# A change to a kernel

A Trainium2 kernel in raw Bass. Each change is traced through the code before it is run; then its result is given, and at the end why.

## The inputs

The reference program's inputs, by name, type and shape:

~~~text
x: float32 [16, 128, 256]
ctx_1024: float32 [16, 128, 256]
L0_attn_Wqkv: float32 [768, 256]
L0_attn_bqkv: float32 [768]
L0_attn_gq: float32 [256]
L0_attn_gk: float32 [256]
L0_attn_Wout: float32 [256, 256]
L0_attn_bout: float32 [256]
L0_attn_gout: float32 [256]
L0_xattn_Wq: float32 [256, 256]
L0_xattn_Wk: float32 [256, 256]
L0_xattn_Wv: float32 [256, 256]
L0_xattn_Wproj: float32 [256, 256]
L0_ffn_attention_mask: float32 [4, 1, 1024, 1024]
L0_ffn_position_ids: int32 [4, 1024]
L0_ffn_router_w: float32 [256, 1]
L0_ffn_router_b: float32 [1]
L0_ffn_wq: float32 [256, 256]
L0_ffn_wk: float32 [256, 256]
L0_ffn_wv: float32 [256, 256]
L0_ffn_wo: float32 [256, 256]
L0_ffn_w1: float32 [256, 1024]
L0_ffn_w2: float32 [1024, 256]
L0_ffn_ln1: float32 [256]
L0_ffn_ln2: float32 [256]
L1_attn_w_qkv: float32 [256, 768]
L1_attn_b_qkv: float32 [768]
L1_attn_w_proj: float32 [256, 256]
L1_attn_b_proj: float32 [256]
L1_xattn_Wq: float32 [256, 256]
L1_xattn_Wk: float32 [256, 256]
L1_xattn_Wv: float32 [256, 256]
L1_xattn_Wo: float32 [256, 256]
L1_xattn_bo: float32 [256]
L1_ffn_router_w: float32 [16, 256]
L1_ffn_bias: float32 [16]
L1_ffn_gate_w: float32 [16, 256, 256]
L1_ffn_up_w: float32 [16, 256, 256]
L1_ffn_down_w: float32 [16, 256, 256]
L1_ffn_sh_gate_w: float32 [256, 512]
L1_ffn_sh_up_w: float32 [256, 512]
L1_ffn_sh_down_w: float32 [512, 256]
~~~

## The kernel

This version passes the check below. Parts that the changes do not touch are left out, as marked.

~~~python
from contextlib import ExitStack
import numpy as np
import concourse.bass as bass
from concourse import mybir
from concourse.alu_op_type import AluOpType as ALU
F32 = mybir.dt.float32
F32R = mybir.dt.float32r
BF16 = mybir.dt.bfloat16
I32 = mybir.dt.int32
ACT = mybir.ActivationFunctionType
AX = mybir.AxisListType
P = 128
B = 16
D = 256
KC = D // P
H = 16
# ... lines 17 to 22 left out
NW = P + HH
# ... lines 24 to 27 left out
S = SEL * TSEQ
F0 = 1024
FC = F0 // P
XW = D + 2
E = 16
# ... lines 33 to 39 left out
NY = 2
SR, YR, UR = 8, 4, 8
GROUPS, TOPG, TOPK = 4, 2, 4
EPG = E // GROUPS
MOE_SCALE = 2.5
RMS_EPS = 1.1920929e-07
LIN_EPS = 1e-06
FFN_EPS = 1e-06
LN_EPS = 1e-05
NEG = -1e30
FAR = -3e38
BIG = 3e38
MAGIC = 1.5 * 2.0 ** 23
PI = float(np.pi)
def layout(*fields):
    at, where = 0, {}
    for name, width in fields:
        where[name] = slice(at, at + width)
        at += width
    return where, at
# ... lines 60 to 66 stand in the diff
SPARSE, N_SPARSE = layout(("tri", P), ("ones", P), ("slotno", NSLOT), ("thr", TMAX), ("upto", E * E))
def constants():
    c = np.zeros((P, N_CONST), np.float32)
    p = np.arange(P)[:, None]
    j = np.arange(P)[None, :]
    c[:, CONST["ident"]] = p == j
    c[:, CONST["causal"]] = np.where(j <= p, 0.0, NEG)
    c[:, CONST["before"]] = j < p
    c[:, CONST["blocks"]] = p // HD == j // HD
    c[:, CONST["heads"]] = p // HD == np.arange(HH)[None, :]
    c[:, CONST["quads"]] = p // HD % QH == np.arange(QH)[None, :]
    c[:, CONST["pairs"]] = p // HD % 2 == np.arange(2)[None, :]
    inv = (1.0 / np.float32(10000.0) ** (np.arange(0, HD, 2, dtype=np.float32) / HD)).astype(np.float32)
    angle = np.arange(P, dtype=np.float32)[:, None] * inv[None, :]
    c[:, CONST["cos"]] = np.tile(np.repeat(np.cos(angle), 2, axis=1), (1, H))
    sine = np.stack([-np.sin(angle), np.sin(angle)], axis=-1).reshape(P, HD)
    c[:, CONST["sin"]] = np.tile(sine, (1, H))
    c[:, CONST["slots"]] = j
    c[:, CONST["seqslot"]] = (np.arange(B) % TSEQ)[None, :] * SEL
    c[:S, CONST["apart"]] = np.where(p[:S] // SEL == j[:, :S] // SEL, 0.0, FAR)
    c[:, CONST["invfreq"]] = inv
    c[:, CONST["key"]] = E - np.arange(E)
    c[:, CONST["half"]] = -0.5
    c[:, CONST["ln_eps"]] = LN_EPS
    c[:, CONST["rms_eps"]] = RMS_EPS
# ... lines 92 to 115 left out
class Turn:
    def __init__(self, b, p, half):
        self.b, self.p, self.half = b, p, half
        self.peeled = isinstance(b, int)
def turn(b):
    return Turn(b, b % 2, b // 2)
class Step:
    def __init__(self, sem, n, round=0, turns=B, tiles=0):
        self.sem, self.n, self.round, self.turns, self.tiles = sem, n, round, turns, tiles
    def again(self, round):
        return Step(self.sem, self.n, round, self.turns, self.tiles)
    def at(self, t, k, back=0):
# ... lines 128 to 132 left out
def wait(eng, step, t, k, back=0):
    if t.peeled and t.b + step.turns * step.round < back:
        return
    eng.wait_ge(step.sem, step.at(t, k, back))
def wait_end(eng, step):
    eng.wait_ge(step.sem, step.end())
def pipelined(eng, stages, start=0, stop=B, peel=0):
    deepest = max(lag for _, lag in stages)
    first = start + max(deepest + deepest % 2 + 2, peel)
    def iteration(i):
        for stage, lag in stages:
            if start <= i - lag < stop:
                stage(turn(i - lag))
    for i in range(start, first):
        iteration(i)
    with eng.Fori(first // 2, stop // 2) as j:
        for u in (0, 1):
            for stage, lag in stages:
                b = u - lag
                stage(Turn(2 * j + b, b % 2, j + b // 2))
    for i in range(stop, stop + deepest):
        iteration(i)
class Slot:
    def __init__(self, b, r, j):
        self.b, self.r, self.j = b, r, j
        self.p = r % 2
        self.peeled = isinstance(b, int)
    def ring(self, n, back=0):
        return (self.r - back) % n
    def lap(self, n, back=0):
# ... lines 163 to 177 left out
def chained(eng, rounds):
    deepest = max(lag for _, lag in rounds[0])
    total = B * len(rounds)
    for i in range(total + deepest):
        for k, (_, lag) in enumerate(rounds[0]):
            b = i - lag
            if 0 <= b < total and rounds[b // B][k][0] is not None:
                rounds[b // B][k][0](turn(b % B))
def build(nc, a):
    out = a["out"]
    with ExitStack() as ctx:
        def sb(name, shape, dt=F32):
            return ctx.enter_context(nc.sbuf_tensor(name, shape, dt))
        def sem(name):
            return ctx.enter_context(nc.semaphore(name))
        def step(name, n, turns=B, tiles=0):
            return Step(sem(name), n, 0, turns, tiles)
        bank = [ctx.enter_context(nc.psum_tensor(f"bank{i}", [P, 512], F32)) for i in range(8)]
        X = sb("X", [P, B, XW])
        const = sb("const", [P, N_CONST])
# ... lines 198 to 205 left out
        bn = [sb(f"bn{i}", [P, 6]) for i in range(2)]
        mv = [sb(f"mv{i}", [P, 2]) for i in range(2)]
# ... lines 208 to 210 left out
        def c(name, n=P):
            return const[0:n, CONST[name]]
        def row(name, n=P):
            return rows[0:n, ROWS[name]]
        ident = c("ident")
        ARENA, PLAIN, LATE = 42248, 14600, 14600
        with nc.sbuf_tensor("arena", [P, ARENA], F32) as arena:
# ... lines 218 to 220 left out
        class Carve:
            def __init__(self, at):
                self.at = at
            def __call__(self, *shape):
                n = int(np.prod(shape))
                self.at += self.at % 2
                view = arena[:, self.at:self.at + n]
                self.at += n
                assert self.at <= ARENA, self.at
                if len(shape) == 2:
                    view = view.rearrange("p (a b) -> p a b", b=shape[1])
                if len(shape) == 3:
                    view = view.rearrange("p (a b c) -> p a b c", b=shape[1], c=shape[2])
                return view
        A = Carve(0)
        a_w = A(KC, 3 * D)
        a_wout = A(KC, D)
        a_cos = A(2 * D)
# ... lines 239 to 247 stand in the diff
        a_kv = [A(KC, NW) for _ in range(2)]
        a_fT = [A(KC, P) for _ in range(2)]
        a_den = [A(KC, HH) for _ in range(2)]
        a_rden = [A(KC, HH) for _ in range(2)]
# ... lines 252 to 259 stand in the diff
        b_wp = A(KC, D)
        b_A = A(KC, D)
        b_B = A(KC, D)
        b_qT = [A(KC, P) for _ in range(2)]
        b_v = [A(D) for _ in range(2)]
        b_s = [A(P) for _ in range(2)]
        b_nmax = [A(1) for _ in range(2)]
        b_p = [A(P) for _ in range(2)]
        b_sum = [A(1) for _ in range(2)]
        b_rsum = [A(1) for _ in range(2)]
        b_pT = [A(P) for _ in range(2)]
        c_wqkv = A(KC, 3 * D)
        c_wo = A(KC, D)
        c_w1 = A(KC, F0)
        c_w2 = A(FC, D)
        c_mask = A(4, P)
        c_posi = A(4)
        c_rw = A(KC, P)
# ... lines 278 to 280 left out
        A = Carve(0)
# ... lines 282 to 305 left out
        A = Carve(weights_end)
# ... lines 307 to 313 left out
        A = Carve(0)
# ... lines 315 to 329 left out
        A = Carve(max(A.at, 13954))
# ... lines 331 to 333 left out
        A = Carve(PLAIN)
# ... lines 335 to 339 left out
        A = Carve(0)
# ... lines 341 to 356 left out
        A = Carve(B * KC * P)
        s_x = [A(GW) for _ in range(SR)]
        s_y = [A(D) for _ in range(YR)]
        A = Carve(0)
        t_bn, t_mv = A(B, 6), A(B, 2)
        t_std, t_rstd, t_off, t_shift = A(B), A(B), A(B), A(B)
        A = Carve(LATE)
# ... lines 364 to 386 left out
        l_fc = sem("l_fc")
        l_w = [sem("l_w_early"), sem("l_w_late")]
        l_sc = [sem(f"l_sc{i}") for i in range(3)]
        l_hs = [sem("l_hs0"), sem("l_hs1")]
        l_sx = [sem(f"l_sx{i}") for i in range(SR)]
        l_sy = [sem(f"l_sy{i}") for i in range(YR)]
        s_out = sem("s_out")
        t_add, t_bns, t_var, t_pow, t_neg, t_out = (sem(f"t_{name}") for name in ("add", "bns", "var", "pow", "neg", "out"))
        a_tab = sem("a_tab")
        copied = step("copied", 1)
        turned = step("turned", 1)
        xt_done = step("xt_done", 1)
        stats = step("stats", 2)
        rstd = step("rstd", 2)
        normed = step("normed", 1)
        a_qkp = step("a_qkp", 1)
        a_vp = step("a_vp", 1)
# ... lines 404 to 410 stand in the diff
        a_relu = step("a_relu", 2)
        a_kvp = step("a_kvp", 1)
        a_fTp = step("a_fTp", 1)
        a_kvm = step("a_kvm", 2)
        a_fTc = step("a_fTc", 1)
        a_nd = step("a_nd", 1)
        a_div = step("a_div", 3)
        a_atp = step("a_atp", 1)
        a_atc = step("a_atc", 1)
# ... lines 420 to 426 stand in the diff
        b_qp = step("b_qp", 1)
        b_vp = step("b_vp", 1)
        b_qc = step("b_qc", 1)
        b_vc = step("b_vc", 1)
        b_sp = step("b_sp", 1)
        b_max = step("b_max", 1)
        b_exp = step("b_exp", 1)
        b_pTp = step("b_pTp", 1)
        b_pTc = step("b_pTc", 2)
        b_yp = step("b_yp", 1)
        b_y = step("b_y", 1)
        c_prep = sem("c_prep")
        c_wp = step("c_wp", 1)
        c_wc = step("c_wc", 1)
        c_cnt = step("c_cnt", 4)
        c_kept = step("c_kept", 1)
        c_hot = step("c_hot", 1)
# ... lines 444 to 511 left out
        A_, B_, D_, E_, C_ = range(5)
# ... lines 513 to 517 left out
        def hold(eng):
            eng.sem_inc(held, 1)
        @block.sync
        def _(sp):
# ... lines 522 to 524 left out
            def load_ctx_b(t):
                if not t.peeled or t.b >= 2:
# ... lines 527 to 531 left out
            def load_ctx_e(t):
                vp = d_vp.again(1)
                if not t.peeled or t.b >= 2:
# ... lines 535 to 538 left out
            load_x(turn(0))
            load_x(turn(1))
            sp.dma_start(const[:], a["const"]).then_inc(l_const, 16)
            load_x(turn(2))
            sp.dma_start(X[:, :, 0:D], a["x"].rearrange("b p d -> p b d")).then_inc(l_x, 16)
            load_x(turn(3))
# ... lines 545 to 548 left out
            load_x(turn(4))
            sp.dma_start(c_wqkv, a["c_wqkv"]).then_inc(l_cw, 16)
            sp.dma_start(c_wo, a["c_wo"]).then_inc(l_cw, 16)
            load_x(turn(5))
            sp.dma_start(c_w1, a["c_w1"]).then_inc(l_cw, 16)
            load_x(turn(6))
            sp.dma_start(c_w2, a["c_w2"]).then_inc(l_cw, 16)
            load_x(turn(7))
# ... lines 557 to 563 left out
            load_ctx_b(turn(0))
            load_ctx_b(turn(1))
# ... lines 566 to 580 left out
            for b in range(5):
                load_ctx_e(turn(b))
            wait_end(sp, d_op.again(0))
            sp.wait_ge(l_fill, 16 * 4)
            for b in range(5, B):
                load_ctx_e(turn(b))
# ... lines 587 to 591 left out
            for b in range(B):
                wait(sp, h_yc, turn(b), 1)
# ... lines 594 to 596 left out
            def load_slot(t):
                if not t.peeled or t.b >= SR:
# ... lines 599 to 601 left out
                load_slot(Slot(i, i, 0))
            wait_end(sp, q_dp)
            for i in range(YR):
                sp.wait_ge(l_sy[i], 16 * ((NSLOT + YR - 1 - i) // YR))
            token_rows = ys[0:NY * B * P, :].rearrange("(b p f) d -> p b f d", p=P, f=NY)
            for i in range(SR):
                sp.dma_start(t_y[:, 2 * i:2 * i + 2], token_rows[:, 2 * i:2 * i + 2]).then_inc(l_sx[i], 16)
            for b in range(B):
                sp.wait_ge(t_out, b + 1)
                sp.dma_start(out[b], t_y[:, b, 1, :]).then_inc(s_out, 16)
            sp.wait_ge(s_out, 16 * B)
        @block.gpsimd
        def _(pool):
            def copy_x(round, before):
                step_ = copied.again(XT[round])
                def stage(t):
                    wait(pool, c_normed if before == C_ else normed.again(before), t, 1)
                    wait(pool, turned.again(XT[round]), t, 1, back=2)
# ... lines 620 to 626 stand in the diff
                    pool.tensor_tensor(lr[t.p][:, 0:1], mv[t.p][:, 1:2], c("ln_eps"), ALU.add).then_inc(rs.sem, 1)
                    wait(pool, rs, t, 1)
                    pool.tensor_tensor(lr[t.p][:, 1:2], lr[t.p][:, 0:1], c("half")[:, 0:1], ALU.pow).then_inc(rs.sem, 1)
                return stage
            pool.wait_ge(l_const, 16)
            def a_swap_(t):
                wait(pool, a_qkb, t, 1)
                wait(pool, a_rope, t, 1, back=2)
                q = a_qk[t.p].rearrange("p (n two) -> p n two", two=2)
                s_ = a_sin.rearrange("p (n two) -> p n two", two=2)
                o = a_sw[t.p].rearrange("p (n two) -> p n two", two=2)
                if t.peeled and t.b == 0:
                    pool.wait_ge(a_tab, 6)
                pool.tensor_tensor(o[:, :, 0], q[:, :, 1], s_[:, :, 0], ALU.mult).then_inc(a_swap.sem, 1)
                pool.tensor_tensor(o[:, :, 1], q[:, :, 0], s_[:, :, 1], ALU.mult).then_inc(a_swap.sem, 1)
            def a_turn_(t):
# ... lines 643 to 661 stand in the diff
                pool.tensor_copy(c_counts[:, t.b, :], c_small[t.p]).then_inc(c_kept.sem, 1)
            pipelined(pool, [(copy_x(C_, B_), 0), (c_kept_, 4)])
            for k in (0, 2):
                if k:
                    for g in range(TILES):
                        for r in range(NQ):
                            pool.wait_ge(d_max.sem, d_max.tile(g, 2 * r + 2))
                            v = c_S[g][0:S, QH * r:QH * (r + 1), :]
                            pool.tensor_tensor(v, v, c_mx[g][0:S, QH * r:QH * (r + 1)].unsqueeze(2)
                                               .to_broadcast([S, QH, S]), ALU.subtract).then_inc(c_sub, 1)
                for g in range(TILES):
                    pool.wait_ge(c_act, stage_at(0 if k == 0 else 5, g))
                    pool.tensor_scalar(c_st[g][0:S, 1 + k:2 + k], c_st[g][0:S, k:k + 1], FFN_EPS, None,
                                       ALU.add).then_inc(c_pool, 1)
                    pool.wait_ge(c_pool, 2 * (k // 2 * TILES + g) + 1)
                    pool.tensor_tensor(c_st[g][0:S, 4 + k:5 + k], c_st[g][0:S, 1 + k:2 + k], c("half", S)[:, 0:1],
                                       ALU.pow).then_inc(c_pool, 1)
            def c_power_(t):
                wait(pool, c_stats, t, 2)
                wait(pool, c_normed, t, 1, back=2)
                pool.tensor_tensor(c_lr[t.p][:, 0:1], c_mv[t.p][:, 1:2], c("ln_eps"), ALU.add).then_inc(c_rstd.sem, 1)
                wait(pool, c_rstd, t, 1)
                pool.tensor_tensor(c_lr[t.p][:, 1:2], c_lr[t.p][:, 0:1], c("half")[:, 0:1], ALU.pow)\
                    .then_inc(c_rstd.sem, 1)
            def c_final_(t):
                wait(pool, c_rstd, t, 2)
                pool.tensor_scalar(X[:, t.b, 0:D], cy[t.p], c_mv[t.p][:, 0:1], c_lr[t.p][:, 1:2],
                                   ALU.subtract, ALU.mult).then_inc(c_normed.sem, 1)
            rounds = []
            for n, round in enumerate((D_, E_)):
# ... lines 692 to 698 left out
                def d_xb_(t, n=n, round=round):
                    wait(pool, c_normed if n == 0 else normed.again(D_), t, 1)
                    wait(pool, d_y.again(n), t, 1, back=2)
                    hold(pool)
                    pool.tensor_tensor(d_xb[t.p], X[:, t.b, 0:D], row("bproj" if n == 0 else "bo"),
                                       ALU.add).then_inc(d_xbc.sem, 1)
                rounds.append([(copy_x(round, C_ if n == 0 else D_), 2), (c_power_ if n == 0 else None, 1),
                               (c_final_ if n == 0 else None, 1), (d_xb_, 5), (d_kx_, 3), (ln_power(round), 6)])
            chained(pool, rounds)
            wait(pool, f_tp, turn(0), 1)
# ... lines 709 to 714 left out
            for b in range(B):
# ... lines 716 to 722 left out
                wait(pool, f_stg, turn(b), 1)
                pool.wait_ge(f_tail.sem, 3 + 2 * (b + 1))
                for k in range(TOPK):
                    pool.indirect_dma_start(grid, bass.IndirectOffsetOnAxis(ap=f_to[:, b, k:k + 1], axis=0),
                                            f_sg[i][:, k, :], None).then_inc(l_sc[i], 16)
            def q_scatter_(t):
                half = t.b % NY
                if t.b >= NY:
                    pool.wait_ge(l_sy[t.ring(YR, NY)], 16 * (t.lap(YR, NY) + 1))
                wait(pool, q_yc, t, 1)
                hold(pool)
                number = s_x[t.ring(SR)].bitcast(I32)[:, D + 1 + half:D + 2 + half]
                pool.indirect_dma_start(ys, bass.IndirectOffsetOnAxis(ap=number, axis=0), s_y[t.ring(YR)], None,
                                        compute_op=ALU.add).then_inc(l_sy[t.ring(YR)], 16)
            for i in range(2):
                pool.wait_ge(l_hs[i], 16 * (B // 2))
            for i in range(NSLOT):
                q_scatter_(Slot(i, i, 0))
            for b in range(0, B, 2):
                pair = slice(b, b + 2)
                pool.wait_ge(t_var, b + 2)
# ... lines 744 to 750 stand in the diff
        def _(pe):
            def turn_x(round, o=bank[0]):
                tu = turned.again(XT[round])
                def stage(t):
                    wait(pe, copied.again(XT[round]), t, 1)
                    wait(pe, xt_done.again(XT[round]), t, 1, back=1)
                    for k in range(KC):
                        m = pe.transpose(o[:, k * P:(k + 1) * P], xs[t.p][:, k * P:(k + 1) * P], ident)
                    m.then_inc(tu.sem, 1)
                return stage
            def product(o, lhs, rhs):
                n = len(lhs)
                for k in range(n):
                    m = pe.matmul(o, lhs[k], rhs[k], start=k == 0, stop=k == n - 1)
                return m
            def split_product(o, lhs, rhs, last=True):
                n = len(lhs)
                for k in range(n):
# ... lines 769 to 776 left out
            def a_qkp_(t):
                pe.wait_ge(l_inT[t.p], 16 * (t.half + 1))
# ... lines 779 to 785 left out
            def a_kv_(t):
                if t.peeled and t.b == 0:
                    pe.wait_ge(l_const, 16)
                wait(pe, a_relu, t, 2)
# ... lines 790 to 809 left out
            def a_op_(t):
                if t.peeled and t.b == 0:
# ... lines 812 to 816 left out
            pipelined(pe, [(a_nd_, 4), (a_kv_, 3), (a_qkp_, 0), (a_atp_, 4), (a_vp_, 1), (a_op_, 4)])
# ... lines 818 to 824 left out
            def b_q_(t):
                wait(pe, xt_done.again(XT[B_]), t, 1)
                wait(pe, b_qc, t, 1, back=1)
                if t.peeled and t.b == 0:
# ... lines 829 to 833 left out
            def b_v_(t):
                pe.wait_ge(l_inT[t.p], 16 * (B // 2 + t.half + 1))
# ... lines 836 to 838 left out
            def b_s_(t):
                pe.wait_ge(l_inT[t.p], 16 * (B // 2 + t.half + 1))
                wait(pe, b_qc, t, 1)
                wait(pe, b_max, t, 1, back=1)
                if t.peeled and t.b == 0:
# ... lines 844 to 846 left out
            def b_pT_(t):
                wait(pe, b_exp, t, 1)
                wait(pe, b_pTc, t, 2, back=1)
                if t.peeled and t.b == 0:
                    wait_end(pe, a_fTc)
                pe.transpose(bank[4][:, 0:P], b_p[t.p], ident).then_inc(b_pTp.sem, 1)
            def b_y_(t):
# ... lines 854 to 856 left out
                if t.peeled and t.b == 0:
                    wait_end(pe, a_div)
                pe.matmul(bank[5][:, 0:D], b_pT[t.p], b_v[t.p], start=True, stop=True).then_inc(b_yp.sem, 1)
            pipelined(pe, [(b_pT_, 3), (b_s_, 2), (turn_x(B_), 0), (b_q_, 1), (b_v_, 2), (b_y_, 3)])
            def c_w_(t):
                wait(pe, xt_done.again(XT[C_]), t, 1)
                wait(pe, c_wc, t, 1, back=1)
                if t.peeled and t.b == 0:
# ... lines 865 to 868 left out
            pipelined(pe, [(turn_x(C_), 0), (c_w_, 1)])
            def c_gather_(g):
                def stage(t):
                    first, last = t.peeled and t.b == TSEQ * g, t.peeled and t.b == TSEQ * (g + 1) - 1
# ... lines 873 to 875 left out
                    m = 3 if not t.peeled else min(t.b, 3)
# ... lines 877 to 882 left out
                    pe.matmul(bank[2 + 4 * g][0:S, 0:XW], c_E[t.p][:, 0:S], X[:, t.b, :],
                              start=first, stop=last).then_inc(c_gp.sem, 1)
                return stage
            def c_masks_(g):
                def stage(t):
                    first, last = t.peeled and t.b == TSEQ * g, t.peeled and t.b == TSEQ * (g + 1) - 1
# ... lines 889 to 892 left out
            for g in range(TILES):
                pipelined(pe, [(c_masks_(g), 2), (c_gather_(g), 1)], TSEQ * g, TSEQ * (g + 1), peel=4)
            pe.wait_ge(l_cw, 96)
            tiles = [(g, turn(g)) for g in range(TILES)]
# ... lines 897 to 1004 left out
            for n, round in enumerate((D_, E_)):
                def weight(i, n=n):
                    return d_w[n][:, :, i * D:(i + 1) * D]
                def d_turn_(t, n=n, round=round):
                    wait(pe, d_qkc.again(n), t, 4, back=1)
                    if n == 0 and t.b + 2 < B:
                        wait(pe, c_y, turn(t.b + 2), 1)
                    turn_x(round, o=bank[1])(t)
                def d_proj_(t, n=n, round=round, weight=weight):
                    wait(pe, xt_done.again(XT[round]), t, 1)
                    wait(pe, d_qkc.again(n), t, 4, back=1)
                    if t.peeled and t.b == 0:
# ... lines 1017 to 1023 left out
                    if n == 1:
                        pe.wait_ge(l_inT[t.p], 16 * (2 * (B // 2) + t.half + 1))
# ... lines 1026 to 1092 left out
            def f_turn_(b):
                wait(pe, normed.again(E_), turn(b), 1)
                wait(pe, f_xt, turn(b), 1, back=2)
                for k in range(KC):
                    m = pe.transpose(bank[b % 2][:, k * P:(k + 1) * P],
                                     X[:, b, k * P:(k + 1) * P], ident)
                m.then_inc(f_tp.sem, 1)
            def f_lg_(b):
                wait(pe, f_xt, turn(b), 1)
                wait(pe, f_lc, turn(b), 1, back=2)
# ... lines 1103 to 1127 left out
            for i in range(B + 2):
                if i < B:
                    h_up_(turn(i))
                if 0 <= i - 1 < B:
                    h_turn_(turn(i - 1))
                if 0 <= i - 2 < B:
                    h_down_(turn(i - 2))
# ... lines 1135 to 1147 left out
            def q_up_(t):
# ... lines 1149 to 1151 left out
                if t.peeled and t.b == 0:
# ... lines 1153 to 1161 left out
            def q_down_(t):
# ... lines 1163 to 1165 left out
                if t.peeled and t.b == 0:
# ... lines 1167 to 1173 left out
        def _(act):
            act.dma_start(a_w, a["a_w"]).then_inc(l_aw, 16)
            first = ROWS["gk"].stop
            act.dma_start(rows[:, 0:first], a["rows"][0:first].partition_broadcast(P)).then_inc(l_rows, 16)
            act.dma_start(a_wout, a["a_wout"]).then_inc(l_awo, 16)
            act.dma_start(rows[:, first:], a["rows"][first:].partition_broadcast(P)).then_inc(l_rest, 16)
            act.dma_start(cols[:], a["cols"]).then_inc(l_rest, 16)
            def copy_xT(round, before, reader, src=bank[0]):
                xd = xt_done.again(XT[round])
                def stage(t):
                    wait(act, turned.again(XT[round]), t, 1)
                    if t.peeled and t.b < 2:
                        if round == E_:
                            wait(act, before, t, 1, back=2)
                        elif before is not None:
                            wait_end(act, before)
                    else:
                        wait(act, reader, t, 1, back=2)
                    act.copy(xT[t.p][:], src[:, 0:D].rearrange("p (k t) -> p k t", k=KC)).then_inc(xd.sem, 1)
# ... lines 1193 to 1210 stand in the diff
                act.copy(a_fT[t.p], bank[4][:, 0:D].rearrange("p (k t) -> p k t", k=KC)).then_inc(a_fTc.sem, 1)
            def a_atc_(t):
                wait(act, a_atp, t, 1)
                wait(act, a_op, t, 1, back=2)
# ... lines 1215 to 1224 stand in the diff
            act.copy(b_B, bank[2][:].rearrange("p (k n) -> p k n", k=KC)).then_inc(b_folded.sem, 1)
            def b_qc_(t):
                wait(act, b_qp, t, 1)
                wait(act, b_sp, t, 1, back=2)
                act.copy(b_qT[t.p], bank[1][:, 0:D].rearrange("p (k t) -> p k t", k=KC)).then_inc(b_qc.sem, 1)
            def b_exp_(t):
                wait(act, b_max, t, 1)
                wait(act, b_pTp, t, 1, back=2)
                wait(act, b_pTc, t, 1, back=2)
                act.activation(b_p[t.p], b_s[t.p], ACT.Exp, bias=b_nmax[t.p], scale=-1.0,
                               accum_out=b_sum[t.p]).then_inc(b_exp.sem, 1)
            pipelined(act, [(copy_xT(B_, None, b_qp), 0), (b_qc_, 1), (b_exp_, 2)])
            def c_U_(t):
                wait(act, c_Up, t, 1)
                wait(act, c_mp, t, 1, back=2)
                act.copy(c_U[t.p][:, 0:S], bank[3][:, 0:S]).then_inc(c_Uc.sem, 1)
                wait(act, c_ETp, t, 1)
                act.copy(c_ET[0:S, t.b, :], bank[5][0:S, 0:P]).then_inc(c_ETc.sem, 1)
            def c_wc_(t):
                wait(act, c_wp, t, 1)
                wait(act, c_cnt, t, 4, back=2)
                act.activation(c_wr[t.p], bank[1][:, 0:P], ACT.Identity, bias=row("router_b")).then_inc(c_wc.sem, 1)
            pipelined(act, [(copy_xT(C_, b_qp, c_wp), 0), (c_wc_, 1)])
            pipelined(act, [(c_U_, 0)])
            tiles = range(TILES)
            for g in tiles:
                act.wait_ge(c_dve, stage_at(0, g))
                act.activation(c_sqs[g][0:S, 0, :], c_sel[g][0:S, 0:D], ACT.Square, scale=D ** -0.5,
                               accum_out=c_st[g][0:S, 0:1]).then_inc(c_act, 1)
# ... lines 1254 to 1291 left out
            for g in tiles:
                act.wait_ge(c_dve, stage_at(5, g))
                act.activation(c_sqs[g][0:S, 1, :], c_x1[g][0:S], ACT.Square, scale=D ** -0.5, accum_out=c_st[g][0:S, 2:3])\
# ... lines 1295 to 1306 left out
            for n, round in enumerate((D_, E_)):
                def d_qkc_(t, n=n):
# ... lines 1309 to 1312 left out
                    for k in range(KC):
                        act.activation(d_kT[t.p][:, k, :], bank[1][:, D + k * P:D + (k + 1) * P], ACT.Identity,
                                       bias=cols[:, KC + k:KC + k + 1] if n == 0 else 0.0).then_inc(qk.sem, 1)
                    for k in range(KC):
                        act.activation(d_qT[t.p][:, k, :], bank[1][:, k * P:(k + 1) * P], ACT.Identity, scale=SCALE,
                                       bias=d_bq[:, k:k + 1] if n == 0 else 0.0).then_inc(qk.sem, 1)
# ... lines 1319 to 1345 left out
            for b in range(B):
                wait(act, f_tp, turn(b), 1)
# ... lines 1348 to 1351 left out
            def f_stage_(b):
                if b >= 3:
                    act.wait_ge(l_sc[b % 3], 64 * (b // 3))
                act.copy(f_sg[b % 3][:, :, 0:D], X[:, b:b + 1, 0:D].to_broadcast([P, 4, D])).then_inc(f_stg.sem, 1)
# ... lines 1356 to 1367 left out
            for i in range(B + 1):
                if i < B:
                    h_silu_(turn(i))
                if i >= 1:
                    h_back_(turn(i - 1))
# ... lines 1373 to 1394 left out
            for b in range(B):
                act.wait_ge(t_neg, b + 1)
                act.activation(t_y[:, b, 1, :], t_y[:, b, 0, :], ACT.Identity, scale=t_rstd[:, b:b + 1],
                               bias=t_shift[:, b:b + 1]).then_inc(t_out, 1)
        @block.vector
        def _(dve):
            def ln_stats(round):
                def stage(t):
                    ln_bn(round)(t)
                    ln_aggr(round)(t)
                return stage
            def ln_bn(round):
                def stage(t):
                    if round == A_:
                        wait(dve, a_y, t, 2)
                    dve.bn_stats(bn[t.p][:], y[t.p][:]).then_inc(stats.sem, 1)
                return stage
# ... lines 1412 to 1432 stand in the diff
            dve.memset(f_fill, 0.0).then_inc(f_filled, 1)
            dve.wait_ge(l_rows, 16)
            for i, gain in enumerate(("gq", "gk")):
                sl = slice(i * D, (i + 1) * D)
                dve.tensor_tensor(a_cos[:, sl], c("cos"), row(gain), ALU.mult).then_inc(a_tab, 1)
                pairs = lambda v: v.rearrange("p (n two) -> p n two", two=2)
                for z in range(2):
                    dve.tensor_tensor(pairs(a_sin[:, sl])[:, :, z], pairs(c("sin"))[:, :, z],
                                      pairs(row(gain))[:, :, 1 - z], ALU.mult).then_inc(a_tab, 1)
            dve.wait_ge(a_tab, 6)
            def a_qkb_(t):
                wait(dve, a_qkp, t, 1)
                wait(dve, a_swap, t, 2, back=2)
                wait(dve, a_sq, t, 2, back=2)
                wait(dve, a_turn, t, 1, back=2)
                dve.tensor_tensor(a_qk[t.p], bank[1][:], row("bqkv")[:, 0:2 * D], ALU.add).then_inc(a_qkb.sem, 1)
            def a_vb_(t):
                wait(dve, a_vp, t, 1)
                wait(dve, a_kvp, t, 1, back=2)
                dve.tensor_tensor(a_v[t.p][:, :, 0:P], bank[2][:, 0:D].rearrange("p (k n) -> p k n", k=KC),
                                  row("bqkv")[:, 2 * D:3 * D].rearrange("p (k n) -> p k n", k=KC), ALU.add)\
                   .then_inc(a_vb.sem, 1)
            def a_rope_(t):
# ... lines 1456 to 1458 left out
            def a_kvm_(t):
# ... lines 1460 to 1466 left out
            def a_div_(t):
                wait(dve, a_nd, t, 1)
                wait(dve, a_atp, t, 1, back=2)
                nd = bank[5][:, 0:KC * NW].rearrange("p (k n) -> p k n", k=KC)
                dve.tensor_scalar(a_den[t.p], nd[:, :, P:NW], LIN_EPS, None, ALU.add).then_inc(a_div.sem, 1)
                wait(dve, a_div, t, 1)
                dve.reciprocal(a_rden[t.p], a_den[t.p]).then_inc(a_div.sem, 1)
                wait(dve, a_div, t, 2)
                dve.tensor_tensor(a_at[t.p].rearrange("p (k h d) -> p k h d", k=KC, h=HH),
                                  nd[:, :, 0:P].rearrange("p k (h d) -> p k h d", h=HH),
                                  a_rden[t.p].unsqueeze(3).to_broadcast([P, KC, HH, HD]), ALU.mult)\
                   .then_inc(a_div.sem, 1)
            def a_ob_(t):
                if t.peeled and t.b == 0:
                    dve.wait_ge(l_rest, 32)
                wait(dve, a_op, t, 1)
                wait(dve, a_osq, t, 1, back=2)
# ... lines 1484 to 1500 stand in the diff
                dve.tensor_copy(b_v[t.p], bank[2][:, 0:D]).then_inc(b_vc.sem, 1)
            def b_max_(t):
                wait(dve, b_sp, t, 1)
                wait(dve, b_exp, t, 1, back=2)
                hold(dve)
                dve.tensor_tensor_reduce(b_s[t.p], bank[3][:, 0:P], c("causal"), -1.0, BIG, ALU.add, ALU.min,
                                         b_nmax[t.p]).then_inc(b_max.sem, 1)
            def b_pTc_(t):
                wait(dve, b_exp, t, 1)
                wait(dve, b_y, t, 1, back=2)
                dve.reciprocal(b_rsum[t.p], b_sum[t.p]).then_inc(b_pTc.sem, 1)
                wait(dve, b_pTp, t, 1)
                wait(dve, b_yp, t, 1, back=2)
                dve.tensor_copy(b_pT[t.p], bank[4][:, 0:P]).then_inc(b_pTc.sem, 1)
            def b_y_(t):
                wait(dve, b_yp, t, 1)
                wait(dve, b_pTc, t, 1)
                wait(dve, normed.again(B_), t, 1, back=2)
                dve.scalar_tensor_tensor(out=y[t.p][:], in0=bank[5][:, 0:D], scalar=b_rsum[t.p],
                                         in1=X[:, t.b, 0:D], op0=ALU.mult, op1=ALU.add).then_inc(b_y.sem, 1)
                wait(dve, b_y, t, 1)
                ln_stats(B_)(t)
            pipelined(dve, [(b_y_, 4), (b_pTc_, 3), (b_max_, 2), (ln_final(B_), 4), (b_vc_, 2)])
# ... lines 1524 to 1526 left out
            dve.tensor_copy(X[:, 0:3, D + 1:D + 2], c_posi.bitcast(I32)[:, 0:3].unsqueeze(2)).then_inc(c_prep, 1)
            dve.tensor_copy(X[:, 3:B, D + 1:D + 2],
                            c_posi.bitcast(I32)[:, 3:4].unsqueeze(2).to_broadcast([P, B - 3, 1])).then_inc(c_prep, 1)
            def c_cnt_(t):
# ... lines 1531 to 1537 left out
                dve.tensor_scalar(c_cmp[t.p][:, 1, :], w, col, 0.0, ALU.is_gt, ALU.add,
                                  accum_out=gt).then_inc(c_cnt.sem, 1)
                dve.tensor_scalar(c_cmp[t.p][:, 2, :], w, col, 0.0, ALU.is_ge, ALU.add,
                                  accum_out=ge).then_inc(c_cnt.sem, 1)
                dve.scalar_tensor_tensor(out=c_cmp[t.p][:, 3, :], in0=w, scalar=col, in1=c("before"),
                                         op0=ALU.is_equal, op1=ALU.mult, accum_out=tie)\
                   .then_inc(c_cnt.sem, 1)
            pipelined(dve, [(c_cnt_, 0)])
# ... lines 1546 to 1557 left out
            chain(dve.tensor_copy(X[:, :, D:D + 1], c_counts[:, :, 0:1]))
# ... lines 1559 to 1563 left out
            pipelined(dve, [(c_hot_, 0)])
# ... lines 1565 to 1569 left out
            for g in tiles:
                wait(dve, c_gp, turn(TSEQ * (g + 1) - 1), 1)
                chain(dve.tensor_copy(c_sel[g][0:S], bank[2 + 4 * g][0:S, 0:XW]))
                wait(dve, c_mp, turn(TSEQ * (g + 1) - 1), 1)
                done(dve.tensor_tensor(c_msk[g][0:S], bank[4 + 3 * g][0:S, 0:S], c("apart", S), ALU.add))
            for g in tiles:
                dve.wait_ge(c_pool, 2 * g + 2)
                done(dve.scalar_tensor_tensor(out=c_hn[g][0:S], in0=c_sel[g][0:S, 0:D], scalar=c_st[g][0:S, 4:5],
                                              in1=row("ln1", S), op0=ALU.mult, op1=ALU.mult))
            two_pi = [6.28125, 1.93500518798828125e-3, 3.0199159819e-7]
            for g in tiles:
                f, nf, r, r2, ov = (c_ang[g][0:S, i, :] for i in range(5))
                chain(dve.tensor_scalar(f, c("invfreq", S), c_sel[g][0:S, D + 1:D + 2], None, ALU.mult))
# ... lines 1583 to 1613 left out
            for g in tiles:
                for r in range(NQ):
# ... lines 1616 to 1621 left out
                    dve.tensor_reduce(c_mx[g][0:S, QH * r:QH * (r + 1)], c_S[g][0:S, QH * r:QH * (r + 1), :], AX.X,
# ... lines 1623 to 1633 left out
            for g in tiles:
                dve.wait_ge(c_pool, 2 * (TILES + g) + 2)
                done(dve.scalar_tensor_tensor(out=c_hn[g][0:S], in0=c_x1[g][0:S], scalar=c_st[g][0:S, 6:7],
                                              in1=row("ln2", S), op0=ALU.mult, op1=ALU.mult))
# ... lines 1638 to 1643 left out
            def c_y_(t):
                wait(dve, c_sp, t, 1)
                wait(dve, c_normed, t, 1, back=2)
                dve.scalar_tensor_tensor(out=cy[t.p], in0=X[:, t.b, 0:D], scalar=keep1[:, t.b:t.b + 1],
# ... lines 1648 to 1651 left out
            def c_aggr_(t):
                wait(dve, c_rstd, t, 1, back=2)
                wait(dve, c_stats, t, 1)
                hold(dve)
                dve.bn_aggr(c_mv[t.p], c_bn[t.p]).then_inc(c_stats.sem, 1)
# ... lines 1657 to 1660 left out
            for n, round in enumerate((D_, E_)):
                def d_vc_(t, n=n):
# ... lines 1663 to 1666 left out
                    if n == 0:
                        dve.tensor_tensor(o, v, row("bv").rearrange("p (h d) -> p h d", h=H), ALU.add)\
# ... lines 1669 to 1671 left out
                def d_max_(r, n=n):
                    dm = d_max.again(n)
                    def stage(t):
# ... lines 1675 to 1677 left out
                        dve.tensor_reduce(mx, s_, AX.X, ALU.max).then_inc(dm.sem, 1)
# ... lines 1679 to 1692 left out
                def d_y_(t, n=n, round=round):
                    wait(dve, d_op.again(n), t, 1)
                    wait(dve, d_xbc.again(n), t, 1)
                    wait(dve, normed.again(round), t, 1, back=2)
# ... lines 1697 to 1699 left out
                rounds.append([(d_div_, 6), (d_max_(0), 4), (c_y_ if n == 0 else None, 0), (d_max_(1), 4),
                               (c_bn_ if n == 0 else None, 0), (d_max_(2), 4), (c_aggr_ if n == 0 else None, 0),
                               (d_y_, 6), (d_max_(3), 4), (d_vc_, 3), (ln_final(round), 6)])
            chained(dve, rounds)
            for b in range(B):
                wait(dve, f_lp, turn(b), 1)
# ... lines 1706 to 1712 left out
            def h_y_(t):
                wait(dve, h_dp, t, 1)
                if t.b >= 2:
                    dve.wait_ge(l_hs[t.p], 16 * t.half)
                dve.tensor_tensor(xs[t.p][:], bank[6 + t.p][:, 0:D], X[:, t.b, 0:D], ALU.add).then_inc(h_yc.sem, 1)
            def shared(i):
                if i < B:
                    h_mul_(turn(i))
                if 0 <= i - 2 < B:
                    h_y_(turn(i - 2))
# ... lines 1723 to 1730 left out
            route(dve.tensor_tensor(f_s, f_sc, row("ebias").unsqueeze(1).to_broadcast([P, B, E]), ALU.add))
# ... lines 1732 to 1738 left out
            route(dve.tensor_reduce(gs, f_pair, AX.X, ALU.max))
# ... lines 1740 to 1750 left out
            route(dve.tensor_reduce(gm, f_c1, AX.X, ALU.add))
# ... lines 1752 to 1756 left out
            key = c("key").unsqueeze(1).to_broadcast([P, B, E])
            flat = lambda v: v.rearrange("p b e -> p (b e)")
            over_e = lambda v: v.unsqueeze(2).to_broadcast([P, B, E])
            for n in range(TOPK):
                eq = f_eq[n]
                route(dve.tensor_reduce(f_m, f_v, AX.X, ALU.max))
                route(dve.tensor_tensor(eq, f_v, over_e(f_m), ALU.is_equal))
                route(dve.tensor_tensor(eq, eq, key, ALU.mult))
                route(dve.tensor_reduce(f_m, eq, AX.X, ALU.max))
                route(dve.tensor_tensor(eq, key, over_e(f_m), ALU.is_equal))
# ... lines 1767 to 1773 left out
                route(dve.tensor_reduce(f_w4[:, :, n], f_tmp, AX.X, ALU.add))
# ... lines 1775 to 1781 left out
            route(dve.tensor_reduce(f_m, f_w4, AX.X, ALU.add))
# ... lines 1783 to 1792 left out
            route(dve.tensor_reduce(f_tot, square, AX.X, ALU.add))
            route(dve.tensor_tensor(square, fc("upto").rearrange("p (e x) -> p e x", x=E),
                                    f_tot.unsqueeze(1).to_broadcast([P, E, E]), ALU.mult))
            route(dve.tensor_reduce(f_cum, square, AX.X, ALU.add))
# ... lines 1797 to 1803 left out
            for n in range(TOPK):
                m = dve.tensor_reduce(f_dst[:, n, :], f_eq[n], AX.X, ALU.add)
# ... lines 1806 to 1812 left out
            route(dve.tensor_reduce(f_sn, passed, AX.X, ALU.add))
# ... lines 1814 to 1822 left out
            def q_y_(t):
                wait(dve, q_dp, t, 1)
                if not t.peeled or t.b >= YR:
# ... lines 1826 to 1834 left out
            def t_aggr_(b):
                dve.wait_ge(t_bns, b + 1)
                dve.bn_aggr(t_mv[:, b, :], t_bn[:, b, :]).then_inc(t_var, 1)
            def t_shift_(b):
                pair = slice(b, b + 2)
                dve.wait_ge(t_pow, 3 * b // 2 + 3)
                dve.tensor_scalar(t_shift[:, pair], t_off[:, pair], -1.0, None, ALU.mult).then_inc(t_neg, 2)
# ... lines 1842 to 1855 left out
def kernel(x, ctx_1024, L0_attn_Wqkv, L0_attn_bqkv, L0_attn_gq, L0_attn_gk, L0_attn_Wout, L0_attn_bout, L0_attn_gout,
# ... lines 1857 to 1878 left out
    arrays = {
# ... lines 1880 to 1882 left out
        "const": constants(),
# ... lines 1884 to 1920 left out
~~~

## The check

Each version is built for the chip and then run in the instruction-level simulator with its race detector on. The run must end, and the outputs must be finite and agree with the reference within bounds. A version can fail by a data race, a semaphore race, a deadlock, NaN or inf, wrong values, a read of memory that it has not written, or a refusal by the build. The simulator fills memory that was never written with NaN and refuses most reads of bytes that still belong to an earlier tile. The race detector takes semaphore waits and drains, with what follows from them, as order. Queue order serves between TensorE's matmuls and transposes, except in the row-tile case below; on another engine it does not order a compute instruction's write after an earlier compute instruction's read, whatever the distance. It also counts as data races, when nothing orders them, two engines on one PSUM bank and 32-partition quadrant, reads included; two matmuls from different row tiles of one tiling mode into one bank and quadrant; and two Pool instructions in which different Q7 cores both read or both write the same 16 partitions, the cores being counted from each operand's start partition. A wait on an engine's compute instruction covers its earlier compute instructions. Most reads of SBUF or PSUM bytes last written under another tensor's name are refused, padding included.

## Change 1, to the kernel above

~~~diff
--- before.py
+++ after.py
@@ -60,7 +60,7 @@
 CONST, N_CONST = layout(("ident", P), ("causal", P), ("before", P), ("blocks", P), ("heads", HH), ("quads", QH),
                         ("pairs", 2),
                         ("cos", D), ("sin", D), ("slots", P), ("seqslot", B), ("apart", S),
-                        ("invfreq", 8), ("key", E), ("half", 2), ("ln_eps", 1), ("rms_eps", 2))
+                        ("invfreq", 8), ("key", E), ("half", 4), ("ln_eps", 1), ("rms_eps", 3))
 ROWS, N_ROWS = layout(("bqkv", 3 * D), ("gq", D), ("gk", D), ("bout", D), ("gout", D), ("ln1", D),
                       ("ln2", D), ("bv", D), ("bproj", D), ("bo", D), ("router_b", 1), ("ebias", E))
 COLS, N_COLS = layout(("bqk", 2 * KC), ("router_w", KC))
@@ -239,9 +239,9 @@
         a_sin = A(2 * D)
         a_qk = [A(2 * D) for _ in range(2)]
         a_v = [A(KC, VW) for _ in range(2)]
-        a_ms = [A(2) for _ in range(2)]
+        a_var = [A(5) for _ in range(2)]
         a_sqs = [A(3, D) for _ in range(2)]
-        a_r = [A(2) for _ in range(2)]
+        a_pw = [A(5) for _ in range(2)]
         a_u = [A(2 * D) for _ in range(2)]
         a_sw = [A(2 * D) for _ in range(2)]
         a_f = [A(2 * D) for _ in range(2)]
@@ -252,8 +252,6 @@
         a_at = [A(D) for _ in range(2)]
         a_atT = [A(KC, P) for _ in range(2)]
         a_o = [A(D) for _ in range(2)]
-        a_oms = [A(1) for _ in range(2)]
-        a_or = [A(2) for _ in range(2)]
         b_wq = A(KC, D)
         b_wk = A(KC, D)
         b_wv = A(KC, D)
@@ -404,7 +402,8 @@
         a_qkb = step("a_qkb", 1)
         a_vb = step("a_vb", 1)
         a_sq = step("a_sq", 2)
-        a_rms = step("a_rms", 2)
+        a_pow = step("a_pow", 3)
+        a_ready = sem("a_ready")
         a_swap = step("a_swap", 2)
         a_turn = step("a_turn", 1)
         a_rope = step("a_rope", 1)
@@ -420,7 +419,6 @@
         a_op = step("a_op", 1)
         a_ob = step("a_ob", 1)
         a_osq = step("a_osq", 1)
-        a_orms = step("a_orms", 2)
         a_y = step("a_y", 2)
         b_fold = step("b_fold", 2, 1)
         b_folded = step("b_folded", 2, 1)
@@ -620,7 +618,7 @@
                     pool.tensor_copy(xs[t.p][:], X[:, t.b, 0:D]).then_inc(step_.sem, 1)
                 return stage
             def ln_power(round):
-                st, rs, nd = stats.again(round), rstd.again(round), normed.again(round)
+                st, rs, nd = stats.again(round), rstd.again(round - 1), normed.again(round)
                 def stage(t):
                     wait(pool, st, t, 2)
                     wait(pool, nd, t, 1, back=2)
@@ -643,19 +641,32 @@
                 wait(pool, a_qkb, t, 1)
                 wait(pool, a_relu, t, 2, back=2)
                 pool.tensor_tensor(a_u[t.p], a_qk[t.p], a_cos, ALU.mult).then_inc(a_turn.sem, 1)
-            def a_rms_(t):
-                wait(pool, a_sq, t, 2)
-                wait(pool, a_relu, t, 2, back=2)
-                pool.tensor_tensor(a_ms[t.p], a_ms[t.p], c("rms_eps"), ALU.add).then_inc(a_rms.sem, 1)
-                wait(pool, a_rms, t, 1)
-                pool.tensor_tensor(a_r[t.p], a_ms[t.p], c("half"), ALU.pow).then_inc(a_rms.sem, 1)
-            def a_orms_(t):
-                wait(pool, a_osq, t, 1)
-                wait(pool, a_y, t, 1, back=2)
-                pool.tensor_tensor(a_or[t.p][:, 0:1], a_oms[t.p], c("rms_eps")[:, 0:1], ALU.add).then_inc(a_orms.sem, 1)
-                wait(pool, a_orms, t, 1)
-                pool.tensor_tensor(a_or[t.p][:, 1:2], a_or[t.p][:, 0:1], c("half")[:, 0:1], ALU.pow).then_inc(a_orms.sem, 1)
-            pipelined(pool, [(ln_power(A_), 6), (a_orms_, 5), (a_swap_, 1), (a_turn_, 1), (a_rms_, 1)])
+            def a_power_(t):
+                if not t.peeled or t.b < B:
+                    wait(pool, a_sq, t, 2)
+                    wait(pool, a_relu, t, 2, back=2)
+                else:
+                    wait_end(pool, a_relu)
+                if not t.peeled or t.b < B + 4:
+                    wait(pool, a_osq, t, 1, back=4)
+                    wait(pool, a_y, t, 1, back=6)
+                else:
+                    wait_end(pool, a_y)
+                wait(pool, stats, t, 2, back=6)
+                wait(pool, normed, t, 1, back=8)
+                if t.peeled and t.b == 0:
+                    pool.wait_ge(a_ready, 1)
+                pool.tensor_tensor(a_var[t.p][:, 1:5], a_var[t.p][:, 1:5], eps, ALU.add).then_inc(a_pow.sem, 1)
+                wait(pool, a_pow, t, 1)
+                pool.tensor_tensor(a_pw[t.p][:, 1:5], a_var[t.p][:, 1:5], c("half"), ALU.pow).then_inc(a_pow.sem, 1)
+                wait(pool, a_pow, t, 2)
+                hold(pool)
+                pool.tensor_scalar(a_pw[t.p][:, 0:1], a_var[t.p][:, 0:1], a_pw[t.p][:, 1:2], -1.0,
+                                   ALU.mult, ALU.mult).then_inc(a_pow.sem, 1)
+            eps = const[:, CONST["ln_eps"].start:CONST["rms_eps"].stop]
+            pipelined(pool, [(a_swap_, 1), (a_turn_, 1), (a_power_, 1)], peel=10)
+            for b in range(B, B + 6):
+                a_power_(turn(b))
             pipelined(pool, [(copy_x(B_, A_), 0), (ln_power(B_), 5)])
             def c_kept_(t):
                 wait(pool, c_cnt, t, 4)
@@ -744,7 +755,7 @@
                 pool.tensor_tensor(t_std[:, pair], t_mv[:, pair, 1], c("ln_eps").to_broadcast([P, 2]), ALU.add)\
                     .then_inc(t_pow, 1)
                 pool.wait_ge(t_pow, 3 * b // 2 + 1)
-                pool.tensor_tensor(t_rstd[:, pair], t_std[:, pair], c("half"), ALU.pow).then_inc(t_pow, 1)
+                pool.tensor_tensor(t_rstd[:, pair], t_std[:, pair], c("half")[:, 0:2], ALU.pow).then_inc(t_pow, 1)
                 pool.wait_ge(t_pow, 3 * b // 2 + 2)
                 pool.tensor_tensor(t_off[:, pair], t_mv[:, pair, 0], t_rstd[:, pair], ALU.mult).then_inc(t_pow, 1)
         @block.tensor
@@ -1193,18 +1204,18 @@
                 return stage
             def a_sq_(t):
                 wait(act, a_qkb, t, 1)
-                wait(act, a_rms, t, 2, back=2)
+                wait(act, a_pow, t, 1, back=2)
                 for i in range(2):
                     act.activation(a_sqs[t.p][:, i, :], a_qk[t.p][:, i * D:(i + 1) * D], ACT.Square, scale=D ** -0.5,
-                                   accum_out=a_ms[t.p][:, i:i + 1]).then_inc(a_sq.sem, 1)
+                                   accum_out=a_var[t.p][:, 3 + i:4 + i]).then_inc(a_sq.sem, 1)
             def a_relu_(t):
                 wait(act, a_rope, t, 1)
-                wait(act, a_rms, t, 2)
+                wait(act, a_pow, t, 2)
                 wait(act, a_kvp, t, 1, back=2)
                 wait(act, a_fTp, t, 1, back=2)
                 for i in range(2):
                     act.activation(a_f[t.p][:, i * D:(i + 1) * D], a_u[t.p][:, i * D:(i + 1) * D], ACT.Relu,
-                                   scale=a_r[t.p][:, i:i + 1]).then_inc(a_relu.sem, 1)
+                                   scale=a_pw[t.p][:, 3 + i:4 + i]).then_inc(a_relu.sem, 1)
             def a_fTc_(t):
                 wait(act, a_fTp, t, 1)
                 wait(act, a_nd, t, 1, back=2)
@@ -1215,10 +1226,14 @@
                 act.copy(a_atT[t.p], bank[6][:, 0:D].rearrange("p (k t) -> p k t", k=KC)).then_inc(a_atc.sem, 1)
             def a_osq_(t):
                 wait(act, a_ob, t, 1)
-                wait(act, a_orms, t, 1, back=2)
+                wait(act, a_pow, t, 1, back=-2)
                 act.activation(a_sqs[t.p][:, 2, :], a_o[t.p], ACT.Square, scale=D ** -0.5,
-                               accum_out=a_oms[t.p]).then_inc(a_osq.sem, 1)
-            pipelined(act, [(a_osq_, 5), (a_fTc_, 3), (a_sq_, 1), (a_relu_, 2), (a_atc_, 4)])
+                               accum_out=a_var[t.p][:, 2:3]).then_inc(a_osq.sem, 1)
+            def a_final_(t):
+                wait(act, a_pow, t, 3, back=-6)
+                act.activation(X[:, t.b, 0:D], y[t.p][:], ACT.Identity, scale=a_pw[t.p][:, 1:2],
+                               bias=a_pw[t.p][:, 0:1]).then_inc(normed.sem, 1)
+            pipelined(act, [(a_final_, 8), (a_osq_, 5), (a_fTc_, 3), (a_sq_, 1), (a_relu_, 2), (a_atc_, 4)])
             act.wait_ge(b_fold.sem, 1)
             act.mul(b_A, bank[1][:].rearrange("p (k n) -> p k n", k=KC), SCALE).then_inc(b_folded.sem, 1)
             act.wait_ge(b_fold.sem, 2)
@@ -1412,21 +1427,27 @@
             def ln_aggr(round):
                 st = stats.again(round)
                 def stage(t):
-                    wait(dve, rstd.again(round), t, 1, back=2)
+                    if round == A_:
+                        wait(dve, a_pow, t, 1, back=-4)
+                    else:
+                        wait(dve, rstd.again(round - 1), t, 1, back=2)
                     wait(dve, st, t, 1)
                     hold(dve)
-                    dve.bn_aggr(mv[t.p][:], bn[t.p][:]).then_inc(st.sem, 1)
+                    dve.bn_aggr(a_var[t.p][:, 0:2] if round == A_ else mv[t.p][:], bn[t.p][:]).then_inc(st.sem, 1)
                 return stage
             def ln_final(round, to=None):
                 nd = normed.again(round)
                 def stage(t):
-                    wait(dve, rstd.again(round), t, 2)
+                    wait(dve, rstd.again(round - 1), t, 2)
                     o = X[:, t.b, 0:D] if to is None else to(t)
                     dve.tensor_scalar(o, y[t.p][:], mv[t.p][:, 0:1], lr[t.p][:, 1:2], ALU.subtract, ALU.mult)\
                        .then_inc(nd.sem, 1)
                 return stage
             for i in range(2):
                 dve.memset(a_v[i][:, :, P:VW], 1.0)
+            for i in range(2):
+                m = dve.memset(a_var[i], 1.0)
+            m.then_inc(a_ready, 1)
             dve.wait_ge(l_const, 16)
             dve.tensor_copy(ident_bf[:], ident)
             dve.tensor_copy(causal_bf[:], c("causal"))
@@ -1484,17 +1505,17 @@
                 wait(dve, a_y, t, 1, back=2)
                 dve.tensor_tensor(a_o[t.p], bank[7][:, 0:D], row("bout"), ALU.add).then_inc(a_ob.sem, 1)
             def a_y_(t):
-                wait(dve, a_orms, t, 2)
+                wait(dve, a_pow, t, 2, back=-4)
                 wait(dve, normed, t, 1, back=2)
-                dve.scalar_tensor_tensor(out=y[t.p][:], in0=a_o[t.p], scalar=a_or[t.p][:, 1:2], in1=row("gout"),
+                dve.scalar_tensor_tensor(out=y[t.p][:], in0=a_o[t.p], scalar=a_pw[t.p][:, 2:3], in1=row("gout"),
                                          op0=ALU.mult, op1=ALU.mult).then_inc(a_y.sem, 1)
             def a_sum_(t):
                 if t.peeled and t.b == 0:
                     dve.wait_ge(l_x, 16)
                 wait(dve, a_y, t, 1)
                 dve.tensor_tensor(y[t.p][:], y[t.p][:], X[:, t.b, 0:D], ALU.add).then_inc(a_y.sem, 1)
-            pipelined(dve, [(a_ob_, 5), (ln_aggr(A_), 6), (a_div_, 4), (a_kvm_, 3), (ln_final(A_), 6),
-                            (a_rope_, 2), (a_y_, 5), (a_qkb_, 0), (a_sum_, 5), (a_vb_, 1), (ln_bn(A_), 5)])
+            pipelined(dve, [(a_ob_, 5), (ln_aggr(A_), 7), (a_div_, 4), (a_kvm_, 3),
+                            (a_rope_, 2), (a_y_, 6), (a_qkb_, 0), (a_sum_, 6), (a_vb_, 1), (ln_bn(A_), 6)])
             def b_vc_(t):
                 wait(dve, b_vp, t, 1)
                 wait(dve, b_yp, t, 1, back=2)
~~~

### Trace

1. Hunks, in diff order.
   - Const layout: `half` 2→4, `rms_eps` 2→3.
   - Arena: `a_ms`, `a_r`, `a_oms` and `a_or` become `a_var` (5) and `a_pw` (5), two slots each.
   - Steps: `a_rms` and `a_orms` become `a_pow` (3 per turn); `a_ready` is new.
   - `ln_power`: rstd round shifted by −1.
   - Pool: `a_power_`, turns 0 to 21, replaces `a_rms_`, `a_orms_` and `ln_power(A_)`.
   - Tail: `half` sliced to `[:, 0:2]`.
   - ScalarE: `a_sq_`, `a_relu_` and `a_osq_` use the new columns and waits; `a_final_` is added at lag 8.
   - VectorE: `ln_aggr(A_)` moves to lag 7 and writes `a_var[:, 0:2]`; `ln_final(A_)` is gone; `a_y_`, `a_sum_` and `ln_bn(A_)` move to lag 6; `a_var` is memset.

2. Constants. `eps` runs from `ln_eps` (1 column) to the end of `rms_eps` (3 adjacent columns), so 4 columns face `a_var[:, 1:5]`. `half` has 4. Var gets LN_EPS, the other three RMS_EPS. The closure reads `eps` only when called, after its assignment. Shapes agree. Space: 2·(2+2+1+2)=14 words go and 20 come, so growth is small.

3. Meaning of one turn τ. Columns 3:5 hold the squares of τ, column 2 the output square of τ−4, columns 0:2 mean and variance of τ−6. All shifts are even, so one parity slot serves. Pool does three instructions: add in place on 1:5 (count 3τ+1), pow reading `a_var` 1:5 (3τ+2), then `a_pw[t.p][:, 0:1], a_var[t.p][:, 0:1], a_pw[t.p][:, 1:2]` (3τ+3), which reads `a_var` column 0. `Step.at` is left out; n·(b−back)+k is the reading its uses imply.

4. First values. Are unwritten columns read at turn 0? `dve.memset(a_var[i], 1.0)` fills both slots and `pool.wait_ge(a_ready, 1)` precedes the add. ScalarE's first `accum_out` waits on `a_qkb`, a later VectorE instruction, so the memset is covered. Stale columns remain positive under repeated eps additions, so pow stays finite.

5. Deadlock on early trips. `a_power_(4)` needs `a_osq(0)`, ScalarE trip 5; that needs `a_ob(0)`, VectorE trip 5; `a_relu(4)` comes only at trip 6. `a_power_(6)` needs stats(0), VectorE trip 7; `a_final_(0)` waits for it at ScalarE trip 8, by when `a_sq(6)` and `a_osq(2)` were issued at trip 7. On VectorE, `a_y_(2)` at trip 8 waits turn 6. No cycle. At the end Pool runs turn 15 and then 16 to 21; turn 21 supplies `a_final_(15)`.

6. `rstd` rounds. A no longer increments it, so B, D and E use rounds 0, 1 and 2; C has `c_rstd`. For B the back wait is skipped at b<2, and `mv` has no A-round reader now. This is consistent in the printed lines.

7. `normed` is now incremented by ScalarE in A and VectorE in B. Can VectorE's 17th precede ScalarE's 16th? VectorE's `ln_final(B_)` at turn 0 follows `b_pTc_`, which waits on `b_exp(0)`, a ScalarE instruction after `a_final_(15)`. The wait covers earlier ones, so order holds.

8. `a_pw` reuse. Turn τ overwrites what turn τ−2 made. Its readers on other engines are `a_relu(τ−2)`, `a_y(τ−6)` and `a_final_(τ−8)`; the waits are `a_relu` back 2, `a_y` back 6 and `normed` back 8. From turn 16 `wait_end` replaces the first, and from 20 the second. Matched.

9. `a_var` columns 2 to 4, rewritten by ScalarE. `wait(act, a_pow, t, 1, back=2)` waits for the add alone, while pow reads the same columns afterwards. Does another wait cover pow? At trip i, `a_sq(i−1)` needs turn i−3 count 2; `a_relu(i−3)` at trip i−1 already did `wait(act, a_pow, t, 2)`. `a_osq(i−5)` needs the same turn, and has the same cover up to trip 18; from trip 8 `a_final_(i−8)` before it also waits turn i−2 count 3. Closed for both.

10. `a_var` columns 0:2, rewritten by VectorE. `ln_aggr(A_)(b)` does `wait(dve, a_pow, t, 1, back=-4)`: turn b+4, add only. The later readers in that turn are pow (column 1) and the multiply (column 0). Pow: `a_y_(b)`, one trip earlier, waited turn b+4 count 2. The multiply needs count 3.

11. Middle trip for the multiply: i=12, b=5, so turn 9 count 3 (30). `a_y_(5)` at trip 11 waited `normed` back 2, which is `a_final_(3)`, and that waited turn 9 count 3. Covered in steady state.

12. First trips. At i=7, b=0: `ln_aggr` writes `a_var[0][:, 0:2]` and the multiply of turn 4 reads `a_var[0][:, 0:1]`, count 15. `ln_aggr` waits 13. `a_y_(0)` at trip 6 waited 14, and its `normed` wait is skipped: `t.b + ... < back` holds for 0<2. The value 15 is waited for by nothing there.

13. Could a roundabout path supply it? It would need a Pool instruction after the multiply, so `a_swap(5)` or later, or turn 5's power. VectorE's `a_qkb_(6)` waits `a_swap(4)` and `a_turn(4)`, both issued before `a_power_(4)`. `a_qkb_(7)` and `a_rope_(5)` come after `ln_aggr(0)` in trip 7. `a_ob_(2)` waits `a_op(2)`, reaching ScalarE's `a_atc(2)` of trip 6 and behind it `a_relu(4)`, which waited count 2 of turn 4 only. `a_relu(5)` needs `a_rope(5)`, still ahead. `a_final_(0)` is at ScalarE trip 8. `hold(pool)` only increments `held`; no wait is in it. The left-out `a_rope_` and `a_kvm_` lines are not guessed at, but the turns they serve at trip 6 are 4 and 3, too early for a later Pool result.

14. So the Pool read and the VectorE write of that column are unordered. The same happens at i=8, b=1: turn 5's multiply (18) against `ln_aggr(1)`, with only 16 and 17 waited. From b=2, `a_y_(2)` waits `normed(0)` and the gap closes. The value made by turns 4 and 5 in `a_pw` column 0 is never consumed, so results would be unharmed, but the accesses touch the same bytes.

15. Remaining: `a_final_` reads `y[t.p]`, overwritten by `a_y_(t+2)` after `normed` back 2; it writes X after stats(t), hence after `a_sum_` read it. Both closed.

16. Weighing: no deadlock, legality, NaN or value fault appears. The one fault is the early-turn write-after-read on `a_var` column 0 between `ln_aggr(A_)` and Pool's turn 4 and 5 multiply. The forecast is a data race report. The doubt is whether a left-out wait supplies the order.

Verdict before the run: it fails with a data race (chance of passing: 23 in 100).

### Result

The version failed with a data race.

~~~text
RaceCondition: Single-core race (core 0)
WRITE(arena) without proper synchronization with prior op READ(arena) which is Pool instruction #35, but this WRITE is only synchronized with Pool instructions through #34.
Prior Instruction I-503 :  PL TensorScalarPtr out=[dt.float32@arena_set+6164:[[42248, 128], [1, 1]]] in=[dt.float32@arena_set+4616:[[42248, 128], [1, 1]], dt.float32@arena_set+6165:[[42248, 128], [1, 1]], -1] op0=AluOpType.mult reverse0=False op1=AluOpType.mult reverse1=False apply_transpose=False is_tensor_scalar_addr=False is_scalar_tensor_tensor=False is_tensor_tensor_scan=False negate_second_output=False  update:S[a_pow]++1
Current Instruction I-10582 : DVE BNStatsAggregate out=[dt.float32@arena_set+4616:[[42248, 128], [1, 2]]] in=[dt.float32@bn0_set:[[6, 128], [1, 6]]]  update:S[stats]++1
~~~

## Trying a fix

Steps 12 to 14 found this fault. DVE's `BNStatsAggregate` writes two words at 4616, `a_var[0][:, 0:2]`; Pool's #35, the multiply, reads 4616 and writes 6164, `a_pw[0]` column 0. The repair is to make `ln_aggr(A_)` wait for count 3.

~~~diff
--- before.py
+++ after.py
@@ -1429,5 +1429,5 @@
                 def stage(t):
                     if round == A_:
-                        wait(dve, a_pow, t, 1, back=-4)
+                        wait(dve, a_pow, t, 3, back=-4)
                     else:
                         wait(dve, rstd.again(round - 1), t, 1, back=2)
~~~

Count 3 of turn b+4 is the last reader of columns 0:2 before their rewrite, for b=0 and b=1 as for the rest. It follows count 2, which `a_y_(b)` already awaited, and the multiply needs only that pow, so no new cycle arises. Space and increments stay as they were. The doubt is a second fault behind the first, in left-out lines or where B takes over semaphores and buffers from A. Chance of passing: 85 in 100.

The patched version passed the check.

The run confirms that count 3 is enough for these inputs in the simulator and that no second fault was hidden; the patched version was not run on a chip. The patch cures the race. It gives up the overlap of `ln_aggr(A_)` with the multiply in turns 4 and 5; from b=2 the order was there already. By the code, count 3 in the `a_pow` wait of `a_y_` would serve too, but it would hold back `a_y_(0)` and `a_y_(1)` as well; no run tried it.

## Why change 1 failed

The rule comes from the check: a VectorE write must be ordered, by waits or drains and what follows from them, after every earlier read of its bytes, and a wait on one instruction of a step says nothing of the step's later ones. In the kernel before, count 1 sufficed, because Pool read `mv` only in the add.

On a chip the accesses would be unordered too, but by the code the results stay intact: `a_final_` reads turn b+6, so column 0 of turns 4 and 5 is unused.

The trace in hindsight. Steps 10 to 14 decided it, and they hold. The message shows the pair for b=0; the pair for b=1 was reported by no run and rests on the count in step 14. Steps 3 and 13 leaned on left-out lines, the first for the reading of `Step.at`, the second for `a_rope_` and `a_kvm_`. The failing run settles the doubt of step 16: no left-out wait orders the pair. That the patched version passes with one changed wait supports, in the simulator, the deadlock and ordering checks of steps 5, 7, 8 and 9.

To carry over. When a later instruction of a multi-increment step gains a read of a buffer, raise the overwriter's wait to that instruction's count unless another wait already orders the overwrite after that read, and test the first turns separately, where back waits that lend order are skipped.
